# A change to a kernel

A Trainium2 kernel in raw Bass. Each change is traced through the code before it is run; then its result is given, and at the end why.

## The inputs

From the reference program:

~~~python
kernel_name = 'mk_xattn_ffn_d1_seqx_r2_69ca5d'
~~~

The reference program's inputs, by name, type and shape:

~~~text
x: float32 [1, 4096, 512]
ctx_768: float32 [1, 3202, 384]
mask_BxS_bf1: bool [1, 4096]
mask_BxS2_bf1: bool [1, 3202]
L0_xattn_Wq: float32 [512, 128]
L0_xattn_Wk: float32 [384, 128]
L0_xattn_Wv: float32 [384, 512]
L0_xattn_W_film_in: float32 [512, 1024]
L0_xattn_b_film_in: float32 [1024]
L0_xattn_W_film_out: float32 [512, 1024]
L0_xattn_b_film_out: float32 [1024]
L0_xattn_g_norm_in: float32 [512]
L0_xattn_b_norm_in: float32 [512]
L0_xattn_g_norm_out: float32 [512]
L0_xattn_b_norm_out: float32 [512]
L0_xattn_g_ffn: float32 [512]
L0_xattn_b_ffn: float32 [512]
L0_xattn_W1: float32 [512, 2048]
L0_xattn_b1: float32 [2048]
L0_xattn_W2: float32 [2048, 512]
L0_xattn_b2: float32 [512]
L0_xattn_log_dt: float32 [512]
L0_xattn_A_re: float32 [512, 64]
L0_xattn_A_im: float32 [512, 64]
L0_xattn_C_re: float32 [512, 64]
L0_xattn_C_im: float32 [512, 64]
L0_xattn_D_skip: float32 [512]
L0_xattn_mod_gate: float32 []
L0_ffn_w1: float32 [2048, 512]
L0_ffn_conv_w: float32 [2048, 1, 3]
L0_ffn_conv_b: float32 [2048]
L0_ffn_w2: float32 [512, 2048]
~~~

## The kernel

This version passes the check below. Parts that the changes do not touch are left out, as marked.

~~~python
import math
from contextlib import ExitStack
import numpy as np
import concourse.bass as bass
from concourse import mybir
F32 = mybir.dt.float32
BF16 = mybir.dt.bfloat16
F32R = mybir.dt.float32r
I32 = mybir.dt.int32
U8 = mybir.dt.uint8
ALU = mybir.AluOpType
ACT = mybir.ActivationFunctionType
AX = mybir.AxisListType
P = 128
T, D = 4096, 512
G, DV = 3202, 384
H, DH = 4, 32
INNER = H * DH
TOP = 32
HID = 2048
NS = 64
# ... lines 22 to 24 left out
DC = D // P
VC = DV // P
QUAD = 4
EPS = 1e-5
SCALE = 1.0 / math.sqrt(DH)
# ... lines 30 to 34 left out
BANK = 512
SCORE_CHUNKS = -(-G // BANK)
ROUND = 1.5 * 2 ** 23
def phase_scope(nc):
    scope = ExitStack()
    def sb(name, shape, dt=F32):
        return scope.enter_context(nc.sbuf_tensor(name, shape, dt))
    def ps(name, shape, dt=F32):
        return scope.enter_context(nc.psum_tensor(name, shape, dt))
    return scope, sb, ps
# ... lines 45 to 54 left out
        last = nc.vector.bn_aggr(mv[:, k, :], stats[:, k, :])
# ... lines 56 to 60 left out
        last = nc.vector.tensor_scalar(out[:, k, :], x[:, k, :], mv[:, k, 0:1], rstd[:, k:k + 1],
                                       ALU.subtract, ALU.mult)
    return last
def key_rows(h):
    at = h % 2 * 2 * DH
    return slice(at, at + DH), slice(at + DH, at + 2 * DH), slice(h * DH, (h + 1) * DH)
def prepare_attention(nc, sem, const, a, KT, dram):
    scope, sb, ps = phase_scope(nc)
# ... lines 69 to 72 left out
    with scope:
# ... lines 74 to 84 left out
        tp = ps("tp_prep", [P, DC, BANK])
        qp = ps("qp_prep", [P, BANK])
        kp = ps("kp_prep", [P, BANK])
# ... lines 88 to 93 left out
        with nc.Block() as block:
# ... lines 95 to 141 left out
            def _(dve):
# ... lines 143 to 168 left out
                for q in range(cquads + 1):
                    w = QUAD * P if q < cquads else P + GLAST
                    dve.wait_ge(s["k_high"], q + 1)
                    for h in range(H):
                        high, low, src = key_rows(h)
                        last = nc.vector.tensor_tensor(KT[low, h // 2, q * BANK:q * BANK + w], kp[src, 0:w],
                                                       KT[high, h // 2, q * BANK:q * BANK + w].bitcast(F32), ALU.subtract)
                    last.then_inc(s["k_copied"], 1)
            @block.scalar
            def _(act):
                def root(q):
                    act.wait_ge(s["std_wanted"], q + 1)
                    nc.scalar.activation(rstd[:], mv[:, :, 1], ACT.Sqrt, bias=eps[:, 0:1]).then_inc(s["std_ready"], 1)
                def copy_x(q):
                    act.wait_ge(s["xt_turned"], q + 1)
                    nc.scalar.activation(xtT[:], tp[:], ACT.Copy).then_inc(s["xtT_ready"], 1)
# ... lines 185 to 189 left out
                for q in range(cquads + 1):
                    w = QUAD * P if q < cquads else P + GLAST
                    act.wait_ge(s["cx_turned"], q + 3)
                    nc.scalar.activation(cxT[:, :, 0:w], tp[:, 0:VC, 0:w], ACT.Copy).then_inc(s["cxT_ready"], 1)
                    act.wait_ge(s["k_done"], q + 1)
                    for h in range(H):
                        high, _, src = key_rows(h)
                        last = nc.scalar.activation(KT[high, h // 2, q * BANK:q * BANK + w], kp[src, 0:w], ACT.Copy)
# ... lines 198 to 233 left out
def attention(nc, sem, const, a, KT, dram):
    scope, sb, ps = phase_scope(nc)
    ident, ones = const["ident"], const["ones"]
    with scope:
# ... lines 238 to 260 left out
        score = [ps(f"score{k}", [P, 2, BANK]) for k in range(2)]
        tp = [ps(f"turn{k}", [P, 4, P]) for k in range(2)]
        up = ps("up", [P, BANK])
        fp = ps("fp", [P, BANK])
# ... lines 265 to 278 left out
        def chunk(j):
            return slice(j * BANK, min((j + 1) * BANK, G))
        def chunks_in(k):
            return min(2 * k + 2, SCORE_CHUNKS)
        with nc.Block() as block:
            @block.sync
            def _(sp):
                qd = dram["qt"].rearrange("c (p e d) t -> e d c p t", e=2, d=DH)
                def load_queries(n):
                    for e in range(2):
                        for r in range(2):
                            at = (2 * e + r) * DH
                            sp.dma_start(q[at:at + DH].bitcast(F32), qd[e, :, :, :, bass.ts(n, P)]).then_inc(s["q_in"], 16)
# ... lines 292 to 322 left out
            def _(dve):
# ... lines 324 to 358 left out
                def thresholds(b, heads):
# ... lines 360 to 368 left out
                    at = slice(heads[0], heads[-1] + 1)
                    least = tops[:, b, at, TOP - 1]
                    nc.vector.tensor_scalar(margin[:, at], least, -1.0 - 2.0 ** -23, 2.0 ** -80, ALU.mult, ALU.add)
                    dve.drain()
                    nc.vector.scalar_tensor_tensor(below[:, at], least, -1.0 + 2.0 ** -23, margin[:, at], ALU.mult, ALU.max).then_inc(s["below_ready"], 1)
# ... lines 374 to 414 left out
            def _(act):
# ... lines 416 to 423 left out
                def copy_scores(n, b, h, groups=range(HALVES)):
                    for k in groups:
                        act.wait_ge(s["score_done"], GROUPS * n + HALVES * ORDER.index(h) + k + 1)
                        w = min(2 * BANK, G - 2 * BANK * k)
                        nc.scalar.activation(S[:, b, h, 2 * BANK * k:2 * BANK * k + w],
                                             score[k % 2][:, :, :].rearrange("p c k -> p (c k)")[:, 0:w],
                                             ACT.Copy).then_inc(s["score_copied"], 1)
                def count_kept(n, b, h):
# ... lines 432 to 434 left out
                    nc.scalar.activation(signs, S[:, b, h, :], ACT.Sign, bias=below[:, h:h + 1],
                                         accum_out=count[:, h:h + 1]).then_inc(s["counted"], 1)
                def sums_of_exps(n, b):
# ... lines 438 to 440 left out
                    for h in range(H):
                        nc.scalar.activation(etop[:, h, :], tops[:, b, h, :], ACT.Exp, bias=nmax[:, h:h + 1], scale=SCALE,
                                             accum_out=den[:, h:h + 1])
                    act.drain()
                    nc.scalar.activation(lden[:], den[:], ACT.Ln, scale=float(H)).then_inc(s["lden_ready"], 1)
                def probabilities(n, b, h):
# ... lines 447 to 449 left out
                    nc.scalar.activation(E[:, h % 2, :], S[:, b, h, :], ACT.Exp, bias=ebias[:, b, h:h + 1],
                                         scale=SCALE).then_inc(s["e_ready"], 1)
                def copy_turned(n, b, g):
# ... lines 453 to 456 left out
                    if g < TURNS - 1:
                        nc.scalar.activation(attnT[:, e], tp[e][:], ACT.Copy).then_inc(s["turn_copied"], 1)
                    else:
                        nc.scalar.activation(attnT[:, e, 0:w - 1, :], tp[e][:, 0:w - 1, :], ACT.Copy)
                        nc.scalar.activation(attnT[0:GLAST, e, w - 1, :], tp[e][0:GLAST, w - 1, :], ACT.Copy).then_inc(s["turn_copied"], 1)
                def copy_context(n):
# ... lines 463 to 466 left out
                    nc.scalar.activation(u[:], up[:, 0:DV], ACT.Copy, scale=tmask[:, bass.ds(n, 1)]).then_inc(s["u_copied"], 1)
# ... lines 468 to 538 left out
            def _(pe):
                pe.sem_inc(s["times_done"], 2)
                pe.wait_ge(s["expected_set"], 1)
                def scores(n, h, groups=range(HALVES), freed=None):
                    at = slice(h % 2 * 2 * DH, (h % 2 + 1) * 2 * DH)
                    if h == ORDER[0]:
                        pe.wait_ge(s["q_in"], 16 * 4 * (n + 1))
                    for k in groups:
# ... lines 547 to 549 left out
                        for j in range(2 * k, chunks_in(k)):
                            w = chunk(j).stop - chunk(j).start
                            for part in range(2):
                                last = nc.tensor.matmul(score[k % 2][:, j % 2, 0:w], lhsT=q[at, part, h // 2, :],
                                                        rhs=KT[at, h // 2, chunk(j)], start=(part == 0), stop=(part == 1))
# ... lines 555 to 630 left out
def modulate(nc, sem, const, a, wf, fb, X, dram):
    scope, sb, ps = phase_scope(nc)
    with scope:
# ... lines 634 to 649 left out
        tp = [ps(f"mod_tp{k}", [P, VC, P]) for k in range(2)]
        fp = [ps(f"mod_film{k}", [P, 2, BANK]) for k in range(2)]
        rp = [ps(f"mod_rev{k}", [P, BANK]) for k in range(2)]
# ... lines 653 to 656 left out
        with nc.Block() as block:
# ... lines 658 to 735 left out
            def _(act):
                act.sem_inc(s["X_ready"], 2)
                def root(m, b):
                    act.wait_ge(s["std_wanted"], 2 * m + b + 1)
                    nc.scalar.activation(rstd[:], mv[:, 1:2], ACT.Sqrt, bias=const["eps"][:, 0:1]).then_inc(s["std_ready"], 1)
                def copy_u(m, b):
                    act.wait_ge(s["u_turned"], 2 * m + b + 3)
                    nc.scalar.activation(uT[:, b, 0], tp[b][:], ACT.Copy).then_inc(s["uT_high"], 1)
                def high_x(m, b):
# ... lines 745 to 748 left out
                    nc.scalar.activation(xm_parts[:, b, 0], xm[:, b], ACT.Copy).then_inc(s["xm_high"], 1)
                def copy_x(m, b):
# ... lines 751 to 753 left out
                    nc.scalar.activation(x_by_channel[:, :, bass.ds(n, 1)], rp[b][:].unsqueeze(2), ACT.Copy).then_inc(s["X_ready"], 1)
# ... lines 755 to 815 left out
CHUNKS = TILES
# ... lines 817 to 819 left out
def layer_weights(nc, sem, const, a, W, root, wf, fb, X, mean, dram):
    scope, sb, ps = phase_scope(nc)
    SLICES = HID // BANK
    FC = HID // P
    PIECES = 4
    with scope:
# ... lines 826 to 836 left out
        w1 = sb("lw_w1", [P, 2, DC, BANK])
        offset = sb("lw_offset", [P, DC])
        bias = sb("lw_bias", [1, HID])
# ... lines 840 to 842 left out
        every = sb("lw_every", [P, P])
# ... lines 844 to 848 left out
        pin = ps("lw_pin", [P, 3, 2, PAIRS])
        tp = ps("lw_tp", [P, VC, BANK])
        mp = [ps(f"lw_mp{k}", [P, BANK]) for k in range(2)]
# ... lines 852 to 863 left out
        with nc.Block() as block:
            @block.sync
            def _(sp):
# ... lines 867 to 875 left out
                def load_slice(k):
                    sp.dma_start(w1[:, k % 2], a["W1"].rearrange("(c p) n -> p c n", p=P)[:, :, k * BANK:(k + 1) * BANK]).then_inc(s[f"w1_in{k % 2}"], 16)
                load_film(0)
                load_offset(0)
                sp.dma_start(bias[:], a["b1"].unsqueeze(0)).then_inc(s["bias_in"], 16)
# ... lines 881 to 897 left out
                sp.dma_start(dram["b1"].unsqueeze(0), bias[:]).then_inc(s["bias_stored"], 16)
# ... lines 899 to 910 left out
            def _(pool):
                nc.gpsimd.memset(minus_round[:], -ROUND)
                nc.gpsimd.memset(every[:], 1.0).then_inc(s["every_set"], 1)
# ... lines 914 to 926 left out
            def _(pe):
                pe.wait_ge(s["in"], 16 * 5)
                pe.wait_ge(s["row_set"], 1)
                for e in range(2):
                    at = slice(NS * e, NS * (e + 1))
                    for j in range(4):
                        for c in range(DC):
                            nc.tensor.matmul(pin[at, j // 2, j % 2, NS * c:NS * (c + 1)], lhsT=raw[:, j, c, :],
                                             rhs=const["ident"][:, e::2], start=True, stop=True)
                    last = nc.tensor.matmul(pin[at, 2, 0, :], lhsT=one_row[:], rhs=ldt[0:1, e::2],
# ... lines 937 to 944 left out
                def multiply(side):
                    pe.wait_ge(s[f"film_in{side}"], 16)
                    for j, (c, half) in enumerate(products):
# ... lines 948 to 950 left out
                        for k in range(DC):
                            last = nc.tensor.matmul(mp[j % 2][:], lhsT=wvT[:, k, c * P:(c + 1) * P],
# ... lines 953 to 956 left out
                for k in range(SLICES):
# ... lines 958 to 961 left out
                    nc.tensor.matmul(bank, lhsT=one_row[:, 0:1], rhs=bias[:, k * BANK:(k + 1) * BANK], start=True, stop=False)
# ... lines 963 to 968 left out
                for j in range(2):
                    for k in range(PIECES):
                        last = nc.tensor.matmul(pin[:, 0, 0, j:j + 1], lhsT=every[:], rhs=sizes[:, j, k:k + 1], start=(k == 0), stop=(k == PIECES - 1))
# ... lines 972 to 987 left out
            def _(act):
                act.wait_ge(s["spread"], 1)
                for j in range(5):
                    last = nc.scalar.activation(sc[:, j], pin[:, j // 2, j % 2, :], ACT.Copy)
                last.then_inc(s["sc_ready"], 1)
                act.wait_ge(s["turned"], 1)
                for c in range(VC):
                    last = nc.scalar.activation(wvT[:, :, c * P:(c + 1) * P], tp[:, c, :].rearrange("p (k q) -> p k q", q=P), ACT.Copy)
                last.then_inc(s["turn_copied"], 1)
                act.wait_ge(s["wv_in"], 32)
                def copy(side):
                    for j, (c, half) in enumerate(products):
                        act.wait_ge(s["multiplied"], len(products) * side + j + 1)
                        nc.scalar.activation(wf[:, c, half * D:(half + 1) * D], mp[j % 2][:], ACT.Copy,
                                             scale=gate[:, 0:1]).then_inc(s["copied"], 1)
# ... lines 1003 to 1008 left out
                for k in range(SLICES):
                    act.wait_ge(s["biased"], k + 1)
                    nc.scalar.activation(bias[:, k * BANK:(k + 1) * BANK], tp[0:1, k % VC, :], ACT.Copy).then_inc(s["bias_copied"], 1)
# ... lines 1012 to 1016 left out
                for f in range(FC):
# ... lines 1018 to 1021 left out
                    nc.scalar.activation(turned_w1[:, f // 4 % 2, :, f % 4 * P:(f % 4 + 1) * P], turned_bank(f).rearrange("p (c f) -> p c f", f=P),
                                         ACT.Identity, bias=minus_round[:, 0:1]).then_inc(s["next_copied0"], 1)
# ... lines 1024 to 1148 left out
def s4d(nc, sem, const, a, W, root, X, dram):
    scope, sb, ps = phase_scope(nc)
    GP = PART // 2
    PARTS = D // PART
    RING = 4
    PIECE = 16
    SIDE = P // CHUNKS
# ... lines 1156 to 1160 left out
    BLOCK = POWERS
    BLOCKS = CHUNKS // BLOCK
    BOTH = 2 * GP
    with scope:
# ... lines 1165 to 1178 left out
        tp = [ps(f"s4_tp{k}", [P, 4, P]) for k in range(2)]
        utp = ps("s4_utp", [P, 2, 2, P])
        stp = ps("s4_stp", [P, 2, 2, P])
        ytp = [ps(f"s4_ytp{k}", [P, 4, P]) for k in range(2)]
        yp = ps("s4_yp", [P, OUT, CHUNKS])
        ksp = ps("s4_ksp", [P, P])
# ... lines 1185 to 1197 left out
        with nc.Block() as block:
            @block.sync
            def _(sp):
                sp.wait_ge(s["row_set"], 1)
                by_row = a["D_skip"].rearrange("(g r x) -> x r g", r=ROWS, x=2 * SIDE)
                for j in range(SIDE):
                    for e in range(2):
                        at = CHUNKS * j + e
                        sp.dma_start(skip[at:at + 2 * ROWS:2, :], by_row[2 * j + e], allow_slow_non_contiguous=True).then_inc(s["skip_in"], 16)
                y_by_row = dram["y"].rearrange("(n p) d -> p n d", p=P)
                def load(g, j):
# ... lines 1209 to 1212 left out
                    rows = dram["K"][g, first:first + SIDE, :]
                    skewed = bass.AP(tensor=rows.tensor, offset=rows.offset, ap=[[1, P], [KROW, SIDE], [1, P]])
# ... lines 1215 to 1234 left out
            def _(pool):
# ... lines 1236 to 1239 left out
                def kernel_weights(g):
# ... lines 1241 to 1243 left out
                    for part in range(2):
                        for e in range(2):
                            at = slice(NS * e, NS * (e + 1))
                            last = nc.gpsimd.tensor_scalar(Kz[at, part, :, e:e + CHUNKS * (SIDE - 1) + 1:CHUNKS],
                                                           root[at, part, pairs(g)].rearrange("p (r j) -> p r j", j=SIDE),
# ... lines 1249 to 1251 left out
                def chunk_turn(G):
                    if G:
                        pool.wait_ge(s["S_ready"], G)
                    for to, source in ((turn[:, 0:1], W[:, LEVELS:]), (turn[:, 1:], powers)):
                        for part in range(2):
                            nc.gpsimd.tensor_copy(to[:, :, part, part], source[:, :, 0, both(G)])
                        nc.gpsimd.tensor_copy(to[:, :, 1, 0], source[:, :, 1, both(G)])
                        last = nc.gpsimd.tensor_scalar(to[:, :, 0, 1], source[:, :, 1, both(G)], -1.0, None, ALU.mult)
# ... lines 1260 to 1279 left out
            def _(dve):
                v = nc.vector
                def table(g):
                    b = g % RING
                    at = pairs(g)
                    def products(level, first, w, slot):
                        for part in range(2):
                            v.tensor_tensor(M[:, slot, part, :, :, 0:w], Q[:, b, :, :, first:first + w],
                                            W[:, level, part, at].unsqueeze(1).unsqueeze(3).broadcast_to([P, 2, GP, w]), ALU.mult)
                    def sums(to, w, slot):
                        v.tensor_tensor(Q[:, b, 0, :, to:to + w], M[:, slot, 0, 0, :, 0:w], M[:, slot, 1, 1, :, 0:w], ALU.subtract)
                        return v.tensor_tensor(Q[:, b, 1, :, to:to + w], M[:, slot, 0, 1, :, 0:w], M[:, slot, 1, 0, :, 0:w], ALU.add)
# ... lines 1292 to 1294 left out
                    v.tensor_copy(Q[:, b, :, :, 0], root[:, :, at])
# ... lines 1296 to 1311 left out
                def carry(G):
                    blocks = S[:, G % 2, :, 0:CHUNKS, :].rearrange("p s (b j) n -> p s b j n", j=BLOCK)
                    def products(to, power, source, count):
                        for part in range(2):
                            v.tensor_tensor(to[:, part], source[:, part].unsqueeze(1).broadcast_to([P, 2, count, BOTH]),
                                            turn[:, power - 1, part].unsqueeze(2).broadcast_to([P, 2, count, BOTH]), ALU.mult)
                    def room(slot, count):
                        at = slot * 2 * 2 * BLOCKS * BOTH
                        return R[:, at:at + 4 * count * BOTH].rearrange("p (s o b n) -> p s o b n", s=2, o=2, n=BOTH)
# ... lines 1321 to 1323 left out
                    r = room(0, BLOCKS)
                    for j in range(1, BLOCK):
                        products(r, 1, blocks[:, :, :, j - 1, :], BLOCKS)
# ... lines 1327 to 1332 left out
                    for k in range(1, BLOCKS):
# ... lines 1334 to 1339 left out
                    r = [room(slot, BLOCKS - 1) for slot in range(2)]
                    ends = blocks[:, :, 0:BLOCKS - 1, BLOCK - 1, :]
                    def add(j):
                        return v.tensor_tensor(blocks[:, :, 1:BLOCKS, j, :], blocks[:, :, 1:BLOCKS, j, :], r[j % 2][:, 0], ALU.add)
                    products(r[0], 1, ends, BLOCKS - 1)
                    products(r[1], 2, ends, BLOCKS - 1)
# ... lines 1346 to 1352 left out
                    products(r[0], 3, ends, BLOCKS - 1)
# ... lines 1354 to 1367 left out
            def _(act):
# ... lines 1369 to 1371 left out
                def copy_gathered(g, k):
                    act.wait_ge(s["U_done"], UG * g + k + 1)
                    nc.scalar.activation(UT, utp[:], ACT.Copy).then_inc(s["UT_ready"], 1)
                def copy_states(g, k):
                    act.wait_ge(s["U_turned"], UG * g + k + 1)
                    first = GP * (g % 2) + UP * k
                    for part in range(2):
                        last = nc.scalar.activation(S[:, g // 2 % 2, part, 1:CHUNKS + 1, first:first + UP].rearrange("p c (q k) -> p q k c", k=SIDE),
                                                    stp[:, :, part].rearrange("p q (k c) -> p q k c", k=SIDE), ACT.Copy,
                                                    scale=-1.0 if part else 1.0)
                    last.then_inc(s["U_copied"], 1)
                def gather(g):
                    for j in range(TG):
                        act.wait_ge(s["turned"], TG * g + j + 1)
                        nc.scalar.activation(QT[:, j % 2], tp[j % 2][:], ACT.Copy).then_inc(s["QT_ready"], 1)
# ... lines 1387 to 1394 left out
                    nc.scalar.activation(Krow[:, P:KROW - 1], ksp[:, 1:P], ACT.Copy)
                    nc.scalar.activation(Krow[:, P - 1:P], ksp[:, 0:1], ACT.Identity, bias=skip[:, g:g + 1]).then_inc(s["K_row"], 1)
                    copy_states(g, UG - 1)
                def spread(g):
                    for j in range(YG + 1):
                        if j < YG:
# ... lines 1401 to 1403 left out
                            nc.scalar.activation(yT[:], ytp[j % 2][:], ACT.Copy).then_inc(s["yT_ready"], 1)
                        if j:
# ... lines 1406 to 1409 left out
                            nc.scalar.activation(y[:, :, first:first + OUT], yp[:].rearrange("p d c -> p c d"), ACT.Copy).then_inc(s["y_copied"], 1)
# ... lines 1411 to 1419 left out
            def _(pe):
                def gather(g):
# ... lines 1422 to 1430 left out
                    def sum_kernel(j):
# ... lines 1432 to 1435 left out
                        for part in range(2):
                            for k in range(2):
                                pair = 2 * j + k
                                at = CHUNKS * (pair % SIDE)
                                last = nc.tensor.matmul(ksp[at:at + CHUNKS, :], lhsT=Kz[:, part].rearrange("p r x -> p (r x)")[:, CHUNKS * pair:CHUNKS * (pair + 1)],
# ... lines 1441 to 1453 left out
                    for j in range(TG):
# ... lines 1455 to 1460 left out
                        for e in range(2):
                            for k in range(2):
                                pair = 2 * j + k
                                at = CHUNKS * (pair % SIDE)
                                last = nc.tensor.matmul(utp[at:at + CHUNKS, pair // SIDE % 2, :, NS * e:NS * (e + 1)],
# ... lines 1466 to 1473 left out
                def spread(g):
                    b = g % RING
                    pe.wait_ge(s["S_ready"], g // 2 + 1)
                    def products(j):
                        if YG * g + j >= 2:
                            pe.wait_ge(s["yT_ready"], YG * g + j - 1)
                        for q in range(OUT // SIDE):
# ... lines 1481 to 1487 left out
                            for part in range(2):
                                for k, d in enumerate(channels):
                                    at = slice(NS * (d % 2), NS * (d % 2 + 1))
                                    last = nc.tensor.matmul(ytp[j % 2][CHUNKS * k:CHUNKS * (k + 1), q, :],
                                                            lhsT=S[at, g // 2 % 2, part, 0:CHUNKS, GP * (g % 2) + d // 2],
                                                            rhs=Q[at, b, part, d // 2, 0:P], start=False, stop=(part == 1))
# ... lines 1494 to 1515 left out
def feed_forward(nc, sem, const, a, qstep, dram):
    scope, sb, ps = phase_scope(nc)
    QUADS = TILES // QUAD
    FC = HID // P
    TURN_U, FILM, READ_FILM, TURN_Q = (1, 4, 7, 10), (2, 5, 8, 11), (3, 6, 9, 12), (12, 13, 14, 15)
    TERMS = ((0, 0), (0, 1), (1, 0))
    RING = 3
    with scope:
# ... lines 1524 to 1531 left out
        rows = {n: sb("ff_" + n, [P, D]) for n in ("b2", "g_norm_out", "b_norm_out")}
# ... lines 1533 to 1550 left out
        fl = [ps(f"ff_fl{k}", [P, BANK]) for k in range(2)]
        fp = [ps(f"ff_fp{k}", [P, BANK]) for k in range(2)]
        acc = ps("ff_acc", [P, QUAD, BANK])
# ... lines 1554 to 1566 left out
        with nc.Block() as block:
            @block.sync
            def _(sp):
# ... lines 1570 to 1573 left out
                x2_q = dram["x2"].rearrange("(q k p) d -> q p k d", k=QUAD, p=P)
# ... lines 1575 to 1631 left out
                for n in rows:
                    sp.dma_start(rows[n][:], a[n].partition_broadcast(P)).then_inc(s["rows_in"], 16)
# ... lines 1634 to 1665 left out
            def _(pool):
                nc.gpsimd.memset(zero[:], 0.0).then_inc(s["edges"], 1)
                pool.wait_ge(s["film_in"], 32)
                def front(g, k):
                    n = QUAD * g + k
                    at = xt[:, g % RING, k]
# ... lines 1672 to 1675 left out
                    nc.gpsimd.tensor_tensor(at, at, fb[:, D:2 * D], ALU.add)
                    pool.drain()
                    nc.gpsimd.tensor_tensor(at, at, sc[:], ALU.add).then_inc(s["modulated"], 1)
                def bias(g):
                    for k in range(QUAD):
                        pool.wait_ge(s["h_ready"], QUAD * g + k + 1)
                        last = nc.gpsimd.tensor_tensor(xt[:, g % RING, k], xt[:, g % RING, k], rows["b2"][:], ALU.add)
                    last.then_inc(s["biased"], 1)
                def back(g):
                    pool.wait_ge(s["x_in"], 16 * (g + 1))
                    nc.gpsimd.tensor_tensor(x[:], x[:], rows["b_norm_out"][:].unsqueeze(1).broadcast_to([P, QUAD, D]), ALU.add)
                    for k in range(QUAD):
                        at = xt[:, g % RING, k]
                        pool.wait_ge(s["out_normed"], QUAD * g + k + 1)
                        nc.gpsimd.tensor_tensor(at, at, rows["g_norm_out"][:], ALU.mult)
                        pool.drain()
                        nc.gpsimd.tensor_tensor(x[:, k], x[:, k], at, ALU.add).then_inc(s["x_ready"], 1)
# ... lines 1693 to 1695 left out
                bias(0)
                for g in range(QUADS + 1):
                    if g:
                        back(g - 1)
                    if g + 1 < QUADS:
                        for k in range(QUAD):
                            front(g + 1, k)
                        bias(g + 1)
# ... lines 1704 to 1871 left out
            def _(act):
# ... lines 1873 to 1877 left out
                def root(name, ready, g):
                    act.wait_ge(s[name + "_wanted"], g + 1)
                    nc.scalar.activation(rstd[name][:], mv[name][:, :, 1], ACT.Sqrt, bias=const["eps"][:, 0:1]).then_inc(s[ready], 1)
                def copy_u(g, k):
                    act.wait_ge(s["u_turned"], QUAD * g + k + 1)
                    nc.scalar.activation(uT[:, 0], fl[0][:, 0:DV].rearrange("p (c t) -> p c t", t=P), ACT.Copy).then_inc(s["uT_high"], 1)
                def copy_h(g, k):
                    act.wait_ge(s["h_turned"], QUAD * g + k + 1)
                    nc.scalar.activation(hT[:, 0, :, k * P:(k + 1) * P], fl[k % 2][:].rearrange("p (c t) -> p c t", t=P), ACT.Copy).then_inc(s["hT_high"], 1)
                def copy_q(g, k):
# ... lines 1888 to 1890 left out
                    nc.scalar.activation(qT[:, :, k * P:(k + 1) * P], fl[1][:].bitcast(BF16)[:, 0:D].rearrange("p (c t) -> p c t", t=P),
                                         ACT.Copy).then_inc(s["qT_ready"], 1)
# ... lines 1893 to 1895 left out
                def high1(f):
                    act.wait_ge(s[f"raw1_in{f % 2}"], 16 * (f // 2 + 1))
                    for c in range(DC):
                        last = nc.scalar.activation(W1[:, c, f * P:(f + 1) * P], raw1[f % 2][:, c, :], ACT.Copy, scale=gain[:, c:c + 1])
                    last.then_inc(s["high1"], 1)
                def high2(f):
                    act.wait_ge(s[f"raw2_in{f % 2}"], 16 * (f // 2 + 1))
                    nc.scalar.activation(W2[:, f, :], raw2[f % 2], ACT.Copy).then_inc(s["high2"], 1)
                def turn(g):
                    for f in range(FC):
# ... lines 1906 to 1915 left out
                        nc.scalar.activation(whole[:, F % 2], fp[f % 2][:], ACT.Gelu, bias=b1[:, f:f + 1])
                        nc.scalar.activation(gelu[:, 0, F % RING], fp[f % 2][:], ACT.Gelu, bias=b1[:, f:f + 1]).then_inc(s["gelu_done"], 1)
# ... lines 1918 to 2045 left out
                    if k < 2:
                        pe.wait_ge(s["film_read"], QUAD)
                    turn_h(0, k)
                for g in range(QUADS):
                    turn(g)
                for k in range(QUAD):
                    turn_q(QUADS - 1, k)
def row_steps(nc, sem, const, W1q, W2q, mean, qstep, rowstep, dram):
    scope, sb, ps = phase_scope(nc)
    with scope:
        every = sb("rs_every", [P, P])
        diag = sb("rs_diag", [P, 2, QUAD, P])
        rp = [ps(f"rs_rp{k}", [P, BANK]) for k in range(2)]
        s = {n: sem("rs_" + n) for n in ("weights_in", "diag_ready", "spread", "rows_copied")}
        with nc.Block() as block:
            @block.sync
            def _(sp):
                sp.dma_start(W1q[:], dram["w1q"][:, :, :]).then_inc(s["weights_in"], 16)
                sp.dma_start(W2q[:], dram["w2q"][:, :, :]).then_inc(s["weights_in"], 16)
                sp.wait_ge(s["weights_in"], 32)
            @block.vector
            def _(dve):
                nc.vector.memset(every[:], 1.0)
                nc.vector.memset(rowstep[:, 0:1], 0.0)
                nc.vector.memset(rowstep[:, T + 1:T + 2], 0.0)
                for q in range(TILES // QUAD):
                    if q >= 2:
                        dve.wait_ge(s["spread"], q - 1)
                    for k in range(QUAD):
                        n = QUAD * q + k
                        last = nc.vector.tensor_scalar(diag[:, q % 2, k, :], const["ident"][:], qstep[:, n:n + 1], None, ALU.mult)
                    last.then_inc(s["diag_ready"], 1)
            @block.tensor
            def _(pe):
                for q in range(TILES // QUAD):
                    pe.wait_ge(s["diag_ready"], q + 1)
                    if q >= 2:
                        pe.wait_ge(s["rows_copied"], q - 1)
                    nc.tensor.matmul(rp[q % 2][:], lhsT=every[:], rhs=diag[:, q % 2].rearrange("p k t -> p (k t)"),
                                     start=True, stop=True).then_inc(s["spread"], 1)
            @block.scalar
            def _(act):
                for q in range(TILES // QUAD):
                    act.wait_ge(s["spread"], q + 1)
                    nc.scalar.activation(rowstep[:, 1 + q * BANK:1 + (q + 1) * BANK], rp[q % 2][:], ACT.Copy,
                                         scale=mean[:, 0:1]).then_inc(s["rows_copied"], 1)
                act.wait_ge(s["rows_copied"], TILES // QUAD)
def bit_feed_forward(nc, sem, const, a, W1q, W2q, mean, rowstep, dram, out):
    scope, sb, ps = phase_scope(nc)
    FC = HID // P
    JC = FC // 2
    ROWS = 114
# ... lines 2098 to 2103 stand in the diff
        tap_bias = sb("bf_tap_bias", [P, FC])
        qin = sb("bf_qin", [P, 2, DC, STEP + 2], BF16)
        x2 = sb("bf_x2", [P, 2, QUAD, D])
        conv = sb("bf_conv", [P, DEEP, 2, STEP])
        g = sb("bf_silu", [P, 2, FC, STEP])
        gq = sb("bf_gq", [P, 2, FC, STEP], BF16)
        size = sb("bf_size", [P, DEEP, 2, STEP])
        high = sb("bf_high", [P, 2, STEP])
        top = sb("bf_top", [P, STEP])
        most = sb("bf_most", [P, QUAD])
        step = sb("bf_step", [P, QUAD])
        undo = sb("bf_undo", [P, 4, QUAD])
# ... lines 2116 to 2125 stand in the diff
            "stored0", "stored1")}
        def rows(n):
            return min(STEP, T - STEP * n) // QUAD
        def tokens(n):
            return slice(STEP * n, STEP * n + QUAD * rows(n))
        def part(n, j):
            return g[:, n % 2, 2 * j:2 * j + 2, 0:QUAD * rows(n)]
        with nc.Block() as block:
            @block.sync
            def _(sp):
                def load(n):
                    if n >= 2:
                        sp.wait_ge(s["first_done"], JC * (n - 1))
                    sp.dma_start(qin[:, n % 2, :, 0:QUAD * rows(n) + 2],
                                 dram["qT"][:, :, STEP * n:STEP * n + QUAD * rows(n) + 2]).then_inc(s[f"q_in{n % 2}"], 16)
                def load_x(n):
                    if n >= 2:
                        sp.wait_ge(s[f"stored{n % 2}"], 16 * (n // 2))
                    sp.dma_start(x2[0:rows(n), n % 2], dram["x2"][tokens(n), :].rearrange("(k p) d -> p k d", k=QUAD)).then_inc(s[f"x_in{n % 2}"], 16)
                def store(n):
                    sp.wait_ge(s["y_ready"], QUAD * (n + 1))
                    sp.dma_start(out[tokens(n), :].rearrange("(k p) d -> p k d", k=QUAD), x2[0:rows(n), n % 2]).then_inc(s[f"stored{n % 2}"], 16)
                load(0)
                sp.dma_start(taps[:], a["conv_w"].rearrange("(f p) o k -> p f (o k)", p=P), allow_slow_non_contiguous=True).then_inc(s["taps_in"], 16)
                sp.dma_start(tap_bias[:], a["conv_b"].rearrange("(f p) -> p f", p=P), allow_slow_non_contiguous=True).then_inc(s["taps_in"], 16)
                load(1)
                load_x(0)
                load_x(1)
                for n in range(2, BLOCKS + 2):
                    if n < BLOCKS:
                        load(n)
                    if n >= 4:
                        store(n - 4)
                        if n - 2 < BLOCKS:
                            load_x(n - 2)
                for n in range(BLOCKS - 2, BLOCKS):
                    store(n)
                for b in range(2):
                    sp.wait_ge(s[f"stored{b}"], 16 * ((BLOCKS + 1 - b) // 2))
            @block.gpsimd
            def _(pool):
                nc.gpsimd.memset(every[:], 1.0).then_inc(s["set"], 1)
                def scaling(n, j):
                    nc.gpsimd.tensor_tensor(part(n, j), part(n, j), scale[:, n % 2, 0:QUAD * rows(n)].unsqueeze(1).broadcast_to([P, 2, QUAD * rows(n)]),
                                            ALU.mult).then_inc(s["scaled"], 1)
                def quantise(n, j):
                    pool.wait_ge(s["scaled"], JC * n + j + 1)
                    if n >= 2:
                        pool.wait_ge(s["second_done"], QUAD * (n - 1))
                    nc.gpsimd.tensor_scalar(gq[:, n % 2, 2 * j:2 * j + 2, 0:QUAD * rows(n)], part(n, j), ROUND, ROUND,
                                            ALU.add, ALU.subtract).then_inc(s["quantised"], 1)
                for n in range(BLOCKS):
                    pool.wait_ge(s["scale_ready"], n + 1)
                    scaling(n, 0)
                    for j in range(JC):
                        if j + 1 < JC:
                            scaling(n, j + 1)
                        quantise(n, j)
            @block.vector
            def _(dve):
# ... lines 2186 to 2192 stand in the diff
                    w = QUAD * rows(n)
                    dve.wait_ge(s["tapped0"], JC * n + j + 1)
                    for k in range(1, 3):
                        dve.drain()
# ... lines 2197 to 2203 stand in the diff
                    dve.drain()
                    dve.wait_ge(s["sized"], JC * n + j + 1)
                    if j == 1:
                        v.tensor_tensor(high[:, :, 0:w], size[:, 0, :, 0:w], size[:, 1, :, 0:w], ALU.max).then_inc(s["raised"], 2)
                    elif j:
                        v.tensor_tensor(high[:, :, 0:w], size[:, j % DEEP, :, 0:w], high[:, :, 0:w], ALU.max).then_inc(s["raised"], 1)
                    if j == JC - 1:
                        dve.drain()
                        v.tensor_tensor(top[:, 0:w], high[:, 0, 0:w], high[:, 1, 0:w], ALU.max).then_inc(s["top_done"], 1)
                def steps(n):
                    r = rows(n)
                    dve.wait_ge(s["top_turned"], n + 1)
                    v.tensor_reduce(most[0:r], mp[0:r], AX.X, ALU.max)
                    dve.drain()
                    v.tensor_scalar(most[0:r], most[0:r], LEAST, None, ALU.max)
                    dve.drain()
                    v.reciprocal(step[0:r], most[0:r])
                    v.tensor_scalar(undo[0:r, n % 4], most[0:r], mean[0:r, 1:2], 1.0 / LEVEL, ALU.mult, ALU.mult)
                    dve.drain()
                    v.tensor_scalar(step[0:r], step[0:r], LEVEL, None, ALU.mult)
                    dve.drain()
                    for k in range(QUAD):
                        last = v.tensor_scalar(diag[0:r, r * k:r * (k + 1)], const["ident"][0:r, 0:r], step[0:r, k:k + 1], None, ALU.mult)
                    last.then_inc(s["steps_ready"], 1)
                def finish(n, k):
                    r = rows(n)
# ... lines 2230 to 2236 stand in the diff
                for n in range(BLOCKS + 3):
                    for j in range(JC):
                        if n < BLOCKS:
                            if j + 1 < JC:
                                dequantise(n, j + 1)
                            elif n + 1 < BLOCKS:
                                dequantise(n + 1, 0)
                            add_taps(n, j)
                        if j and n < BLOCKS:
                            raise_high(n, j - 1)
                        if j == 0 and 1 <= n <= BLOCKS:
                            raise_high(n - 1, JC - 1)
                        if j == 2 and 1 <= n <= BLOCKS:
                            steps(n - 1)
                        if j > LAG and 2 <= n <= BLOCKS + 1:
                            finish(n - 2, j - LAG - 1)
                        if j == 0 and n >= 3:
                            finish(n - 3, QUAD - 1)
            @block.scalar
            def _(act):
                act.wait_ge(s["taps_in"], 32)
                act.wait_ge(s["set"], 1)
                def first_tap(n, j):
                    w = QUAD * rows(n)
                    if JC * n + j >= DEEP:
                        act.wait_ge(s["silu_done"], JC * n + j - DEEP + 1)
# ... lines 2263 to 2269 stand in the diff
                    act.wait_ge(s["tapped"], JC * n + j + 1)
                    if n >= 2:
                        act.wait_ge(s["quantised"], JC * (n - 2) + j + 1)
                    nc.scalar.activation(part(n, j), conv[:, j % DEEP, :, 0:QUAD * rows(n)], ACT.Silu).then_inc(s["silu_done"], 1)
                def copy_scale(n):
# ... lines 2275 to 2281 stand in the diff
                        act.wait_ge(s["raised"], JC * n + j - DEEP + 1)
                    nc.scalar.activation(size[:, j % DEEP, :, 0:QUAD * rows(n)], part(n, j), ACT.Abs).then_inc(s["sized"], 1)
                first_tap(0, 0)
                for n in range(BLOCKS + 1):
                    for j in range(JC):
                        if n < BLOCKS:
                            if j + 1 < JC:
                                first_tap(n, j + 1)
                            elif n + 1 < BLOCKS:
                                first_tap(n + 1, 0)
                        if j == 0 and n:
                            measure(n - 1, JC - 1)
                        if n < BLOCKS:
                            if j:
                                measure(n, j - 1)
                            silu(n, j)
                        if j == 3 and 1 <= n <= BLOCKS:
                            copy_scale(n - 1)
            @block.tensor
            def _(pe):
                pe.wait_ge(s["set"], 1)
                def first(n, j):
# ... lines 2304 to 2337 stand in the diff
                        if n < BLOCKS:
                            first(n, j)
                        if j == 1 and 1 <= n <= BLOCKS:
                            turn_top(n - 1)
                        if j == 3 and 1 <= n <= BLOCKS:
                            spread_steps(n - 1)
                        if j >= LAG and n >= 2:
                            second(n - 2, j - LAG)
def xattn_ffn(nc, a, out):
    whole = ExitStack()
    with whole:
        held = []
        def sem(name):
            held.append(nc.alloc_semaphore(name=name))
            return held[-1]
        def end_phase():
            nc.clear_and_free_semaphores(held)
            nc.all_engine_barrier()
            held.clear()
        def sb(name, shape, dt=F32):
            return whole.enter_context(nc.sbuf_tensor(name, shape, dt))
        dram = {
            "xt": nc.dram_tensor("scratch_xt", (T, D), F32).ap(),
            "qt": nc.dram_tensor("scratch_qt", (2, P, T), F32).ap(),
            "u": nc.dram_tensor("scratch_u", (T, DV), F32).ap(),
            "x2": nc.dram_tensor("scratch_x2", (T, D), F32).ap(),
            "qT": nc.dram_tensor("scratch_qT", (P, DC, T + 2), BF16).ap(),
            "wf": nc.dram_tensor("scratch_wf", (P, VC, 2 * D), F32).ap(),
            "fb": nc.dram_tensor("scratch_fb", (P, 2 * D), F32).ap(),
            "b1": nc.dram_tensor("scratch_b1", (HID,), F32).ap(),
            "K": nc.dram_tensor("scratch_K", (D // PART, P, KROW), F32).ap(),
            "y": nc.dram_tensor("scratch_y", (T, D), F32).ap(),
            "w1l": nc.dram_tensor("scratch_w1l", (HID // P, P, D), F32).ap(),
            "w2l": nc.dram_tensor("scratch_w2l", (HID // P, P, D), F32).ap(),
            "w1q": nc.dram_tensor("scratch_w1q", (P, DC, HID), BF16).ap(),
            "w2q": nc.dram_tensor("scratch_w2q", (P, HID // P, D), BF16).ap(),
        }
        const = {"ident": sb("ident", [P, P]), "ones": sb("ones", [P, 1]),
                 "eps": sb("eps", [P, 1]),
                 "ident_bf": sb("ident_bf", [P, P], BF16)}
        ident_made = sem("ident_made")
        with nc.Block() as block:
            @block.gpsimd
            def _(pool):
                nc.gpsimd.memset(const["ident"][:], 0.0)
                nc.gpsimd.memset(const["ones"][:], 1.0)
                nc.gpsimd.memset(const["eps"][:], EPS)
                pool.drain()
                nc.gpsimd.affine_select(out=const["ident"][:], in_=const["ident"][:], compare_op=ALU.not_equal, fill=1.0,
                                        base=0, pattern=[[-1, P]], channel_multiplier=1).then_inc(ident_made, 1)
                pool.wait_ge(ident_made, 1)
                nc.gpsimd.tensor_copy(const["ident_bf"][:], const["ident"][:]).then_inc(ident_made, 1)
# ... lines 2390 to 2399 left out
        rows = ExitStack()
        with rows:
            X = rows.enter_context(nc.sbuf_tensor("X", [P, TILES, D], F32))
# ... lines 2403 to 2419 left out
        with third:
            W1q = third.enter_context(nc.sbuf_tensor("W1q", [P, DC, HID], BF16))
            W2q = third.enter_context(nc.sbuf_tensor("W2q", [P, HID // P, D], BF16))
            rowstep = third.enter_context(nc.sbuf_tensor("rowstep", [P, T + 2], F32))
            row_steps(nc, sem, const, W1q, W2q, mean, qstep, rowstep, dram)
            end_phase()
            bit_feed_forward(nc, sem, const, a, W1q, W2q, mean, rowstep, dram, out)
# ... lines 2427 to 2447 left out
~~~

## The check

Each version is built for the chip and then run in the instruction-level simulator with its race detector on. The run must end, and the outputs must be finite and agree with the reference within bounds. A version can fail by a data race, a semaphore race, a deadlock, NaN or inf, wrong values, a read of memory that it has not written, or a refusal by the build. The simulator fills memory that was never written with NaN and refuses most reads of bytes that still belong to an earlier tile. The race detector takes semaphore waits and drains, with what follows from them, as order. Queue order serves between TensorE's matmuls and transposes, except in the row-tile case below; on another engine it does not order a compute instruction's write after an earlier compute instruction's read, whatever the distance. It also counts as data races, when nothing orders them, two engines on one PSUM bank and 32-partition quadrant, reads included; two matmuls from different row tiles of one tiling mode into one bank and quadrant; and two Pool instructions in which different Q7 cores both read or both write the same 16 partitions, the cores being counted from each operand's start partition. A wait on an engine's compute instruction covers its earlier compute instructions. Most reads of SBUF or PSUM bytes last written under another tensor's name are refused, padding included.

## Change 1, to the kernel above

~~~diff
--- before.py
+++ after.py
@@ -2098,6 +2098,7 @@
     STEP = QUAD * ROWS
     BLOCKS = -(-T // STEP)
     DEEP = 4
+    RING = 3
     LAG = 4
     with scope:
         taps = sb("bf_taps", [P, FC, 3])
@@ -2116,10 +2117,10 @@
         diag = sb("bf_diag", [P, STEP])
         every = sb("bf_every", [P, P])
         scale = sb("bf_scale", [P, 2, STEP])
-        hp = [ps(f"bf_hp{k}", [P, 2, BANK]) for k in range(2)]
-        op = [ps(f"bf_op{k}", [P, BANK]) for k in range(2)]
+        hp = [ps(f"bf_hp{k}", [P, 2, BANK]) for k in range(RING)]
+        op = ps("bf_op", [P, BANK])
         mp = ps("bf_mp", [P, QUAD, P])
-        sp_ = ps("bf_sp", [P, BANK])
+        step_rows = mp.rearrange("p k d -> p (k d)")
         s = {n: sem("bf_" + n) for n in (
             "taps_in", "q_in0", "q_in1", "x_in0", "x_in1", "set", "first_done", "dequantised", "tapped0", "tapped", "silu_done", "sized", "raised", "top_done",
             "top_turned", "steps_ready", "steps_spread", "scale_ready", "scaled", "quantised", "second_done", "y_ready",
@@ -2186,7 +2187,7 @@
                 v = nc.vector
                 def dequantise(n, j):
                     w = QUAD * rows(n) + 2
-                    at = hp[j % 2][:, :, 0:w]
+                    at = hp[(JC * n + j) % RING][:, :, 0:w]
                     dve.wait_ge(s["first_done"], JC * n + j + 1)
                     v.tensor_tensor(at, at, rowstep[:, STEP * n:STEP * n + w].unsqueeze(1).broadcast_to([P, 2, w]), ALU.mult).then_inc(s["dequantised"], 1)
                 def add_taps(n, j):
@@ -2197,7 +2198,7 @@
                         for e in range(2):
                             f = 2 * j + e
                             to = conv[:, j % DEEP, e, 0:w]
-                            last = v.scalar_tensor_tensor(to, hp[j % 2][:, e, k:k + w], taps[:, f, k:k + 1], to, ALU.mult, ALU.add)
+                            last = v.scalar_tensor_tensor(to, hp[(JC * n + j) % RING][:, e, k:k + w], taps[:, f, k:k + 1], to, ALU.mult, ALU.add)
                     last.then_inc(s["tapped"], 1)
                 def raise_high(n, j):
                     w = QUAD * rows(n)
@@ -2230,7 +2231,7 @@
                     if k == 0:
                         dve.wait_ge(s[f"x_in{n % 2}"], 16 * (n // 2 + 1))
                     dve.wait_ge(s["second_done"], QUAD * n + k + 1)
-                    v.scalar_tensor_tensor(x2[0:r, n % 2, k], op[k % 2][0:r, :], undo[0:r, n % 4, k:k + 1], x2[0:r, n % 2, k],
+                    v.scalar_tensor_tensor(x2[0:r, n % 2, k], op[0:r, :], undo[0:r, n % 4, k:k + 1], x2[0:r, n % 2, k],
                                            ALU.mult, ALU.add).then_inc(s["y_ready"], 1)
                 dve.wait_ge(s["taps_in"], 32)
                 dequantise(0, 0)
@@ -2263,7 +2264,7 @@
                     act.wait_ge(s["dequantised"], JC * n + j + 1)
                     for e in range(2):
                         f = 2 * j + e
-                        last = nc.scalar.activation(conv[:, j % DEEP, e, 0:w], hp[j % 2][:, e, 0:w], ACT.Identity, bias=tap_bias[:, f:f + 1],
+                        last = nc.scalar.activation(conv[:, j % DEEP, e, 0:w], hp[(JC * n + j) % RING][:, e, 0:w], ACT.Identity, bias=tap_bias[:, f:f + 1],
                                                     scale=taps[:, f, 0:1])
                     last.then_inc(s["tapped0"], 1)
                 def silu(n, j):
@@ -2275,7 +2276,7 @@
                     act.wait_ge(s["steps_spread"], n + 1)
                     if n >= 2:
                         act.wait_ge(s["scaled"], JC * (n - 1))
-                    nc.scalar.activation(scale[:, n % 2, 0:QUAD * rows(n)], sp_[:, 0:QUAD * rows(n)], ACT.Copy).then_inc(s["scale_ready"], 1)
+                    nc.scalar.activation(scale[:, n % 2, 0:QUAD * rows(n)], step_rows[:, 0:QUAD * rows(n)], ACT.Copy).then_inc(s["scale_ready"], 1)
                 def measure(n, j):
                     act.wait_ge(s["silu_done"], JC * n + j + 1)
                     if JC * n + j >= DEEP:
@@ -2304,34 +2305,34 @@
                     w = QUAD * rows(n) + 2
                     if j == 0:
                         pe.wait_ge(s[f"q_in{n % 2}"], 16 * (n // 2 + 1))
-                    if JC * n + j >= 2:
-                        pe.wait_ge(s["tapped"], JC * n + j - 1)
+                    if JC * n + j >= RING:
+                        pe.wait_ge(s["tapped"], JC * n + j - RING + 1)
                     for e in range(2):
                         f = 2 * j + e
                         for c in range(DC):
-                            last = nc.tensor.matmul(hp[j % 2][:, e, 0:w], lhsT=W1q[:, c, f * P:(f + 1) * P], rhs=qin[:, n % 2, c, 0:w],
+                            last = nc.tensor.matmul(hp[(JC * n + j) % RING][:, e, 0:w], lhsT=W1q[:, c, f * P:(f + 1) * P], rhs=qin[:, n % 2, c, 0:w],
                                                     start=(c == 0), stop=(c == DC - 1))
                     last.then_inc(s["first_done"], 1)
                 def turn_top(n):
                     r = rows(n)
                     pe.wait_ge(s["top_done"], n + 1)
+                    if n:
+                        pe.wait_ge(s["scale_ready"], n)
                     for k in range(QUAD):
                         last = nc.tensor.transpose(mp[0:r, k, :], top[:, r * k:r * (k + 1)], const["ident"][:])
                     last.then_inc(s["top_turned"], 1)
                 def spread_steps(n):
                     r = rows(n)
                     pe.wait_ge(s["steps_ready"], n + 1)
-                    if n:
-                        pe.wait_ge(s["scale_ready"], n)
-                    nc.tensor.matmul(sp_[:, 0:QUAD * r], lhsT=every[0:r, :], rhs=diag[0:r, 0:QUAD * r], start=True, stop=True).then_inc(s["steps_spread"], 1)
+                    nc.tensor.matmul(step_rows[:, 0:QUAD * r], lhsT=every[0:r, :], rhs=diag[0:r, 0:QUAD * r], start=True, stop=True).then_inc(s["steps_spread"], 1)
                 def second(n, k):
                     r = rows(n)
                     if k == 0:
                         pe.wait_ge(s["quantised"], JC * (n + 1))
-                    if QUAD * n + k >= 2:
-                        pe.wait_ge(s["y_ready"], QUAD * n + k - 1)
+                    if QUAD * n + k:
+                        pe.wait_ge(s["y_ready"], QUAD * n + k)
                     for f in range(FC):
-                        last = nc.tensor.matmul(op[k % 2][0:r, :], lhsT=gq[:, n % 2, f, r * k:r * (k + 1)], rhs=W2q[:, f, :], start=(f == 0), stop=(f == FC - 1))
+                        last = nc.tensor.matmul(op[0:r, :], lhsT=gq[:, n % 2, f, r * k:r * (k + 1)], rhs=W2q[:, f, :], start=(f == 0), stop=(f == FC - 1))
                     last.then_inc(s["second_done"], 1)
                 for n in range(BLOCKS + 2):
                     for j in range(JC):
~~~

### Trace

1. The diff, hunk by hunk.
 - `RING = 3` is added beside `DEEP` and `LAG`.
 - PSUM: `hp` goes from 2 to 3 tensors of [P, 2, BANK]; `op` goes from two banks to one; `sp_` disappears; `step_rows` becomes a flat view of `mp`.
 - `dequantise`, `add_taps` and `first_tap` index `hp` by `(JC * n + j) % RING`.
 - `finish` reads the single `op`.
 - `copy_scale` reads `step_rows`.
 - `first` waits on `tapped` at distance RING and writes the ring slot.
 - `turn_top` gains the `scale_ready` wait, `spread_steps` loses it and writes into `mp`.
 - `second` writes the single `op` and waits for `y_ready` at `QUAD * n + k`.

2. Constants. HID = 2048 gives FC = 16 and JC = 8. STEP = 4 * 114 = 456 and BLOCKS = ceil(4096/456) = 9. Blocks 0 to 7 have 114 rows per quarter, and block 8 has 448/4 = 112.

3. PSUM space. Each `hp` tensor is 2 * 512 * 4 = 4096 bytes, two banks, so three take 6 banks. `op` takes 1 and `mp`, 4 * 128 * 4 = 2048 bytes, takes 1. The total is exactly 8 banks. No SBUF tensor changes. A `first` matmul writes at most 458 columns and starts at a bank boundary, so it stays in one bank.

4. Do the three `hp` users agree on a slot? With i = 8n + j, all of `first`, `dequantise`, `first_tap` and `add_taps` use i % 3. Crossing a block, i = 7 uses slot 1 and i = 8 uses slot 2. The lookahead call `dequantise(n + 1, 0)` computes 8(n+1) % 3, the same slot as `first(n + 1, 0)`.

5. Is `hp` overwritten too early? `first` at i = 3 waits for `tapped` >= 3 - 3 + 1 = 1, the end of `add_taps` for i = 0, the last reader of slot 0. A middle trip, i = 22 (slot 1), waits for 20, which covers i = 19, also slot 1. The last, i = 71, waits for 69, covering i = 68. ACT's read is covered too, because `add_taps` waits for `tapped0`. Ordering here holds.

6. Does the merged `mp` bank stay ordered? `turn_top(n)` writes `mp[0:r, k, :]`, and DVE reads it in `steps(n)` after `top_turned`. `spread_steps(n)` then waits for `steps_ready` >= n + 1, incremented by DVE work after the `tensor_reduce` with drains between. ACT's `copy_scale(n)` waits for `steps_spread`. The next `turn_top(n + 1)` waits for `scale_ready` >= n + 1, which is that copy. So PE, DVE and ACT take turns in the bank.

7. Are the bytes right? `mp.rearrange("p k d -> p (k d)")` is contiguous, 512 columns. The spread matmul has `start=True`, writes all 128 partitions because `every[0:r, :]` has 128 columns, and covers 4r columns; `copy_scale` reads the same 4r. Each transpose writes all 128 columns for rows 0:r, and the reduce reads only `mp[0:r]`. As the Trainium skill's PSUM page says, `start` clears written bits over a bank rather than data, so the four transposes do not destroy each other.

8. Does moving the `scale_ready` wait block PE? `turn_top(n)` stands at PE trip (n+1, 1) and wants `copy_scale(n-1)`, at ACT trip (n, 3). For n = 1 that is PE trip (2, 1) against ACT trip (1, 3), long before. PE has already issued `spread_steps(0)` at (1, 3). This wait can be met.

9. Now the single `op`. Reader and writer are ordered: `second` at q = QUAD*n + k waits for `y_ready` >= q, the finish of q - 1, and `finish` waits for `second_done` >= q + 1. No race is possible. The question is whether the queue orders allow that tight alternation.

10. PE order at trip (n, j): `first(n, j)`, then `second(n - 2, j - LAG)` for j >= 4. DVE order at trip (n, j): `dequantise(n, j + 1)` first, then `add_taps(n, j)`, `raise_high`, and last `finish(n - 2, j - LAG - 1)` for j > 4. DVE therefore needs `first(n, j + 1)` before it reaches that finish.

11. Run n = 2. At PE (2, 4), `second(0, 0)` has `QUAD * n + k` = 0, so there is no `y_ready` wait, and `second_done` becomes 1. At PE (2, 5), `first(2, 5)` has i = 21, and its `tapped` wait for 19 is met by DVE trip (2, 2). `first_done` becomes 22. Then `second(0, 1)` waits for `y_ready` >= 1.

12. Who gives that increment? Only `finish(0, 0)`, at DVE trip (2, 5), since j - LAG - 1 = 0 there. Before it in the same trip stands `dequantise(2, 6)`, with `dve.wait_ge(s["first_done"], JC * n + j + 1)` = 16 + 6 + 1 = 23. The 23rd increment is `first(2, 6)`, which PE issues at trip (2, 6), behind the blocked `second(0, 1)`. PE waits for DVE and DVE waits for PE.

13. Could queue behaviour break the cycle? The TensorE page of the Trainium skill says matmuls start and complete in program order and only LDWEIGHTS is pulled ahead, so `first(2, 6)` cannot pass. On DVE, finish is placed after the wait on its own queue, and no other call of `finish(0, 0)` exists; the `j == 0` call begins at n = 3.

14. Did the older distance avoid it? `second(0, 1)` had 1 >= 2 false, no wait. `second(0, 2)`, at PE (2, 6), wanted `y_ready` >= 1 after `first(2, 6)` had been issued, so DVE could pass `dequantise(2, 6)`. The deeper `hp` ring does not help now, since the blockage is PE's issue order rather than a missing slot.

15. Does anything fail sooner? Trips before (2, 5) use the ring and the shared `mp`, both ordered above. The x_in loads and `quantised` >= 8 for block 0 depend on earlier work only. `op[0:r, :]` is fully written by `start=(f == 0)` before being read.

16. Weighing: space, indices, the `mp` sharing and the `hp` ring close. The `y_ready` wait in `second(0, 1)` forms a cycle with `dequantise(2, 6)` on every schedule, with `first_done` at 22 and `y_ready` at 0. The forecast is a deadlock in the third block of the last phase.

Verdict before the run: it deadlocks (chance of passing: 3 in 100).

### Result

The version deadlocked.

~~~text
DeadlockException: Deadlock detected!
simulate(): machine quiescent with 45 timeline(s) still parked — deadlock:
  core 0 I-23186: parked on SemWait { wait: SyncWait { sync_type: semaphore, id: 106, ant_name: Some("bf_first_done"), wait_mode: sem_ge_imm, wait_value: Some(24), wait_reg: None }, receive_overhead_ns: 0 }
  core 0 I-23283: parked on SemWait { wait: SyncWait { sync_type: semaphore, id: 117, ant_name: Some("bf_scale_ready"), wait_mode: sem_ge_imm, wait_value: Some(3), wait_reg: None }, receive_overhead_ns: 35 }
  core 0 I-23797: parked on SemWait { wait: SyncWait { sync_type: semaphore, id: 106, ant_name: Some("bf_first_done"), wait_mode: sem_ge_imm, wait_value: Some(23), wait_reg: None }, receive_overhead_ns: 7 }
  core 0 I-24793: parked on SemWait { wait: SyncWait { sync_type: semaphore, id: 107, ant_name: Some("bf_dequantised"), wait_mode: sem_ge_imm, wait_value: Some(23), wait_reg: None }, receive_overhead_ns: 8 }
  core 0 I-25555: parked on SemWait { wait: SyncWait { sync_type: semaphore, id: 121, ant_name: Some("bf_y_ready"), wait_mode: sem_ge_imm, wait_value: Some(1), wait_reg: None }, receive_overhead_ns: 29 }
[cut]
~~~

## Trying a fix

Step 12 found it: `bf_y_ready` parked at 1 is PE's `second(0, 1)`, and `bf_first_done` parked at 23 is DVE's `dequantise(2, 6)` ahead of `finish(0, 0)`. The repair calls each `finish` one trip earlier, keeping the single `op` bank and its wait.

~~~diff
--- before.py
+++ after.py
@@ -2236,5 +2236,5 @@
                 dve.wait_ge(s["taps_in"], 32)
                 dequantise(0, 0)
-                for n in range(BLOCKS + 3):
+                for n in range(BLOCKS + 2):
                     for j in range(JC):
                         if n < BLOCKS:
@@ -2250,8 +2250,6 @@
                         if j == 2 and 1 <= n <= BLOCKS:
                             steps(n - 1)
-                        if j > LAG and 2 <= n <= BLOCKS + 1:
-                            finish(n - 2, j - LAG - 1)
-                        if j == 0 and n >= 3:
-                            finish(n - 3, QUAD - 1)
+                        if j >= LAG and n >= 2:
+                            finish(n - 2, j - LAG)
             @block.scalar
             def _(act):
~~~

Now `finish(0, 0)` follows `dequantise(2, 5)`, whose `first_done` of 22 comes from `first(2, 5)`, issued before `second(0, 1)`. The same holds for later k and across blocks; `finish(8, 3)` falls in trip (10, 7), so all 36 remain. The new risk is an earlier wait for `x_in` or `second_done`, but `load_x` and `quantised` rest on earlier trips. No space changes. A hidden fault in left-out lines remains possible, though unlikely. Chance of passing: 92 in 100.

The patched version passed the check.

The run confirms that the earlier `finish` calls end the deadlock and that, with the left-out lines included, the outputs agree and no race is found in the simulator; the patched version was not run on a chip. It cures the fault and keeps the ring, the single `op` and the shared `mp`. It gives up a trip of slack: DVE now wants `second(n - 2, j - LAG)` in the trip where PE issues it. Issuing `second` later is another place, untested.

## Why change 1 failed

The deciding rule comes from the code: a wait blocks what its engine's program places after it. Before the change two `op` banks protected these lines, since `second(0, 1)` then ran without a wait. A chip would hang too, since the TensorE page of the Trainium skill keeps matmuls in program order and VectorE strictly FIFO; not run.

The trace in hindsight. The forecast was right, and step 12 decided it. Step 14 correctly names what protected the older kernel. The patched version passed with the three-slot `hp` ring, the shared `mp` bank and the exact fit of 8 banks unchanged, so none of these is a fault under the check. The trace named no second fault, and none showed.

To carry over. When a wait moves closer, as when a double buffer is cut to one, write out the issue order of both engines for the first trip where that wait is live and for the crossings between blocks. Check that the release does not sit behind a wait that needs, directly or through another engine, work which the blocked engine issues only after its own wait.
